# A change to a kernel

A Trainium2 kernel in raw Bass. Each change is traced through the code before it is run; then its result is given, and at the end why.

## The inputs

The reference program's inputs, by name, type and shape:

~~~text
x: float32 [2, 256, 64, 64]
L0_conv_gn_weight: float32 [256]
L0_conv_gn_bias: float32 [256]
L0_conv_qkv_weight: float32 [768, 256]
L0_conv_qkv_bias: float32 [768]
L0_conv_proj_weight: float32 [256, 256]
L0_conv_proj_bias: float32 [256]
L1_conv_gamma0: float32 [256]
L1_conv_beta0: float32 [256]
L1_conv_w0: float32 [256, 256, 3, 3]
L1_conv_gamma1: float32 [256]
L1_conv_beta1: float32 [256]
L1_conv_w1: float32 [256, 256, 3, 3]
~~~

## The kernel

This version passes the check below. Parts that the changes do not touch are left out, as marked.

~~~python
from contextlib import ExitStack
import numpy as np
import concourse.bass as bass
from concourse import mybir
ALU = mybir.AluOpType
ACT = mybir.ActivationFunctionType
F32 = mybir.dt.float32
F16 = mybir.dt.float16
AX = mybir.AxisListType
RMAX = bass.bass_isa.ReduceOp.max
P = 128
B, C, H, W = 2, 256, 64, 64
CB = C // P
HEADS = 4
HD = C // HEADS
GROUPS = 32
N = H * W
TB = 512
NB = N // TB
KT = N // P
QT = TB // P
UNITS = 2 * QT * NB
PBUF = 4
TAPS = 9
# ... lines 25 to 28 left out
SHIFT = 32768.0
RANGE = 4096.0
GN_MAX = float(np.sqrt(C // GROUPS * N))
BN_MAX = float(np.sqrt(B * N))
GW, GB, QKVB, PB, BN0, BN1 = 0, 2, 4, 10, 12, 16
# ... lines 34 to 41 stand in the diff
THREE = [kt for kt in range(15) if kt % 4 in (1, 2)]
def units_of(kt):
    first = 2 * kt + sum(t < kt for t in THREE)
    if kt in THREE:
        return [first], [first + 1], [first + 2]
    return ([first], [], [first + 1]) if first < UNITS else ([], [], [])
NORM_PARTS = {kt: n for n, kt in enumerate((15, 17, 18, 19, 21, 22, 23, 25))}
NP = len(NORM_PARTS)
def adds_until(kt, last):
    if kt in DVE_TILES[last]:
# ... lines 52 to 57 left out
def build(nc, x, qkv_t, proj_t, w0_t, w1_t, par_d, const_d, out):
    x1_d = nc.dram_tensor("x1_scratch", (B, CB, P, N), F32, kind="Internal").ap()
    with ExitStack() as top:
        def sem(name):
            return top.enter_context(nc.semaphore(name))
        def sb(stack, name, shape, dt=F32):
            return stack.enter_context(nc.sbuf_tensor(name, shape, dt))
        ps = top.enter_context(nc.psum_tensor("ps", [P, 8, TB], F32))
        ps_s = ps[:, 0:4, :].rearrange("p (s h) n -> p s h n", s=2)
        ps_max = ps[:, 4:6, :]
        ps_o = ps[:, 6, :]
# ... lines 69 to 75 stand in the diff
        gn_b = sb(top, "gn_b", [P, B * CB])
        bound = sb(top, "bound", [P, 4])
        fscale = sb(top, "fscale", [P, 4])
# ... lines 79 to 81 left out
        conv_scale = sb(top, "conv_scale", [P, 2])
        bn_st = sb(top, "bn_st", [P, CB, B * NB, 6])
        xt = sb(top, "xt", [P, 2, CB, TB])
# ... lines 85 to 102 stand in the diff
            return ctx.enter_context(nc.semaphore(name))
# ... lines 104 to 111 stand in the diff
        mv = sb("mv", [P, B * CB, 2])
        mvg = sb("mvg", [P, B * CB, 2])
# ... lines 114 to 118 left out
        xnb = sb("xnb", [P, CB])
        cbound = sb("cbound", [P, 2, CB])
# ... lines 121 to 142 stand in the diff
            act.dma_start(const[:], const_d).then_inc(const_in, 16)
# ... lines 144 to 165 stand in the diff
        def _(pe):
            mm = nc.tensor.matmul
            pe.wait_ge(wq_abs_ready, 1)
# ... lines 169 to 175 left out
            for m in range(CB):
                for c in range(CB):
# ... lines 178 to 186 stand in the diff
               start=True, stop=True).then_inc(gmean_mm, 1)
            pe.wait_ge(dev_ready, 1)
            mm(g.ps[:, 2, 0:B * CB], const[:, GAVG:GAVG + P], dev[:], start=True, stop=True).then_inc(gdev_mm, 1)
            pe.sem_inc(g.pv_done, 1)
            pe.sem_inc(g.proj_ready, 4)
        @block.vector
        def _(dve):
            steps = [0]
            def step(ins):
                steps[0] += 1
                ins.then_inc(small, 1)
                dve.wait_ge(small, steps[0])
            v = nc.vector
            dve.wait_ge(par_in, 16)
            step(v.scalar_tensor_tensor(out=apar[:], in0=par[:], scalar=-1.0, in1=par[:], op0=ALU.mult, op1=ALU.max))
            v.scalar_tensor_tensor(out=xnb[:], in0=apar[:, GW:GW + 2], scalar=GN_MAX, in1=apar[:, GB:GB + 2],
                                   op0=ALU.mult, op1=ALU.add).then_inc(xnb_ready, 1)
# ... lines 204 to 221 stand in the diff
            step(v.tensor_scalar(g.fscale[:], rb[:], RANGE, None, ALU.mult))
            step(v.tensor_scalar(g.exp_scale[:], g.bound[:, 0:1], g.bound[:, 1:2], 1.0 / (RANGE * RANGE * HD ** 0.5),
# ... lines 224 to 232 stand in the diff
            v.tensor_tensor(dev[:], tmp[:], tmp[:], ALU.mult).then_inc(dev_ready, 1)
            dve.wait_ge(gdev_mm, 1)
            v.scalar_tensor_tensor(out=var[:], in0=g.ps[:, 2, 0:B * CB], scalar=GN_EPS, in1=mvg[:, :, 1],
                                   op0=ALU.add, op1=ALU.add).then_inc(var_ready, 1)
            dve.wait_ge(std_ready, 1)
            step(v.reciprocal(var[:], std[:]))
            for b in range(B):
                s = slice(b * CB, (b + 1) * CB)
                step(v.tensor_tensor(g.gn_a[:, s], var[:, s], par[:, GW:GW + 2], ALU.mult))
# ... lines 242 to 249 stand in the diff
        def sem(name):
            return ctx.enter_context(nc.semaphore(name))
# ... lines 252 to 260 stand in the diff
        acc_pool = sb("acc_pool", [P, 2 * TB])
        tot = sb("tot", [P, 2 * TB])
        o_raw = sb("o_raw", [P, TB])
# ... lines 264 to 280 stand in the diff
        split_done = sem("split_done")
        qlo_done = sem("qlo_done")
# ... lines 283 to 288 left out
        o_copied = sem("o_copied")
        rec_done = sem("rec_done")
        norm_done = sem("norm_done")
# ... lines 292 to 295 left out
        q2_ready = sem("q2_ready")
        out_ready = sem("out_ready")
# ... lines 298 to 339 stand in the diff
                pool.wait_ge(hi_ready, pn * 2 + 1)
                for h in range(2):
                    nc.gpsimd.tensor_tensor(q2[h][own[h], cols(n2 * 2 + s)], y32[own[h], s, 0],
                                            q1[h][own[h], cols(n2 * 2 + s)], ALU.subtract).then_inc(qlo_done, 1)
            def sums(pair, qb, first, last):
                it = pair * NB + qb
                tiles, base = POOL_TILES[last], adds_before(POOL_ADDS, pair, qb)
                for n in range(1, POOL_ADDS[last] + 1):
                    pool.wait_ge(exp_done, it * KT + (tiles[n] + 1))
# ... lines 349 to 363 left out
            with pool.Fori(0, B) as b:
                with pool.Fori(0, 2) as hp:
# ... lines 366 to 368 left out
                    pair = b * 2 + hp
# ... lines 370 to 374 left out
        def _(act):
            def project(b, hp, n2, s):
                pn = (b * 2 + hp) * NB + n2 * 2 + s
                for j, dst in enumerate((q1, k1)):
                    act.wait_ge(g.proj_ready, 4 + pn * 3 + j + 1)
                    if j:
                        act.wait_ge(split_done, SPLITS * (pn + 1))
                    else:
                        act.wait_ge(qlo_done, 2 + 2 * pn)
                    nc.scalar.activation(y32[:, s, j], g.ps_s[:, s, j], ACT.Identity,
                                         bias=pair_bias[:, j:j + 1],
                                         scale=g.fscale[:, j:j + 1]).then_inc(y_ready, 1)
                    act.wait_ge(y_ready, 4 + pn * 2 + (j + 1))
                    for h in range(2):
                        last = nc.scalar.activation(dst[h][own[h], cols(n2 * 2 + s)], y32[own[h], s, j], ACT.Copy)
                    if j:
                        for h in range(2):
                            last = nc.scalar.activation(k2[h][own[h], cols(n2 * 2 + s)], y32[own[h], s, j], ACT.Copy)
                    last.then_inc(hi_ready, 1)
            def softmax(pair, qb, first, last=False):
                it = pair * NB + qb
                for kt in range(KT):
                    act.wait_ge(s_ready, it * KT + (kt + 1))
                    if kt >= PBUF or not first:
# ... lines 399 to 402 left out
                        act.wait_ge(adder, adds_before(adds, pair, qb) + n)
                    nc.scalar.activation(prob[:, kt % PBUF], g.ps_s[:, kt % 2].rearrange("p h n -> p (h n)"),
                                         ACT.Exp, scale=g.exp_scale[:]).then_inc(exp_done, 1)
                act.wait_ge(g.pv_done, 1 + it * KT + KT)
                if not first:
                    act.wait_ge(norm_done, it * NP)
                nc.scalar.activation(o_raw[:], g.ps_o, ACT.Copy).then_inc(o_copied, 1)
            act.sem_inc(split_done, 2 * SPLITS)
            act.sem_inc(y_ready, 4)
# ... lines 412 to 421 stand in the diff
                            project(b, hp, n2, s)
                    softmax(b * 2 + hp, 0, True)
# ... lines 424 to 436 stand in the diff
                    for c in range(CB):
                        last = mm(g.ps_s[:, s, j], wst[:, c, j, :], xn[:, s, c, :], start=(c == 0), stop=(c == CB - 1))
                    last.then_inc(g.proj_ready, 1)
# ... lines 440 to 445 stand in the diff
                                  start=(c == 0), stop=(c == CB - 1))
                    if maxima and t == 1:
                        first_maxima(it0, n2 - 1, s, [4, 5])
                last.then_inc(g.proj_ready, 1)
                if maxima:
                    first_maxima(it0, n2 - 1, s, [6, 7])
            def first_maxima(it, n2, s, units):
                if units[0] == 0:
                    pe.wait_ge(split_done, SPLITS * (it + n2 * 2 + s + 3))
                for n in units:
                    h, t = n // QT, n % QT
                    pe.wait_ge(mx_used, 1 + it * UNITS + (n2 * 2 + s) * (2 * QT) + n)
# ... lines 458 to 491 left out
            def query_block(it, pair, qb, first, with_max):
                pe.wait_ge(q2_ready, (it + 1) * 2)
                for kt in range(KT):
# ... lines 495 to 509 left out
                    if kt == 5 and not first:
                        column_sums(pair, qb - 1, False)
                    if kt == 29 and with_max:
                        if not first:
# ... lines 514 to 519 stand in the diff
                    it0 = pair * NB
                    for s in range(2):
                        project(b, hp, 0, s, False)
                    with pe.Fori(1, NB // 2) as n2:
                        for s in range(2):
                            project(b, hp, n2, s, True)
                    for s in range(2):
# ... lines 527 to 533 stand in the diff
                        query_block(it0 + qb, pair, qb, False, True)
# ... lines 535 to 549 stand in the diff
            dve.sem_inc(v_copied, 2)
            dve.sem_inc(mx_used, 2)
# ... lines 552 to 558 stand in the diff
                dve.wait_ge(g.proj_ready, 1 + pn * 3)
                for c in range(CB):
                    i = bass.ds(b * CB + c, 1)
                    v.tensor_scalar(xn[:, s, c], xt[:, s, c], g.gn_a[:, i], g.gn_b[:, i],
                                    ALU.mult, ALU.add).then_inc(xn_ready, 1)
                dve.wait_ge(xn_ready, (pn + 1) * CB)
                dve.sem_inc(g.x_used, 1)
            def split_q(b, hp, n2, s):
                pn = (b * 2 + hp) * NB + n2 * 2 + s
                here = cols(n2 * 2 + s)
                dve.wait_ge(g.pv_done, 1 + (b * 2 + hp) * (NB * KT))
# ... lines 570 to 589 left out
            def project_step(b, hp, n2, s, last=False):
                it0 = (b * 2 + hp) * NB
                before, after = (n2 - 1 + s, 1 - s), (n2 + s, 1 - s)
# ... lines 593 to 611 left out
            def write_max_rows(it, qb):
                dve.wait_ge(m_rows, it + 1)
                for h in range(2):
                    s0 = other[h].start
# ... lines 616 to 628 left out
            def query_block(it, pair, hp, qb, first, with_max):
                adds, tiles, base = 0, DVE_TILES[not with_max], adds_before(DVE_ADDS, pair, qb)
                for kt in range(KT + 1):
# ... lines 632 to 634 left out
                    if kt - 1 in tiles:
# ... lines 636 to 640 left out
                        else:
                            dve.wait_ge(sum_ready if first else tot_ready,
# ... lines 643 to 650 left out
                        write_max_rows(it + 1, qb + 1)
            with dve.Fori(0, B) as b:
# ... lines 653 to 663 stand in the diff
                            project_step(b, hp, n2, s)
                    project_step(b, hp, NB // 2 - 1, 0)
                    project_step(b, hp, NB // 2 - 1, 1, True)
                    split_q(b, hp, NB // 2 - 1, 1)
                    split_k(b, hp, NB // 2 - 1, 1)
                    copy_v(b, hp, NB // 2 - 1, 1)
# ... lines 670 to 676 stand in the diff
                        query_block(it0 + qb, pair, hp, qb, False, True)
                    query_block(it0 + (NB - 1), pair, hp, NB - 1, False, False)
                    normalize(it0 + (NB - 1), hp, NB - 1, 0, 1)
                with dve.Fori(0, NB // 2) as n2:
                    for s in range(2):
# ... lines 682 to 688 stand in the diff
                                                   scalar=g.proj_bias[:, m:m + 1], in1=xt[:, s, m],
                                                   op0=ALU.add, op1=ALU.add).then_inc(x1_ready, 1)
                        dve.wait_ge(x1_ready, (nn + 3) * CB)
                        for m in range(CB):
# ... lines 693 to 700 stand in the diff
            return ctx.enter_context(nc.semaphore(name))
        def sb(name, shape, dt=F32):
            return ctx.enter_context(nc.sbuf_tensor(name, shape, dt))
# ... lines 704 to 710 stand in the diff
        brs = sb("brs", [P, CB])
        btmp = sb("btmp", [P, CB])
# ... lines 713 to 717 left out
        relu_done = sem("relu_done")
        hi_done, lo_done = sem("hi_done"), sem("lo_done")
# ... lines 720 to 726 stand in the diff
        @block.sync
        def _(sp):
            def load(l, b, n2, s):
                xl = X0 + (l * B + b) * NB + n2 * 2 + s
# ... lines 731 to 750 stand in the diff
                for c in range(CB):
                    nc.gpsimd.memset(a[:, c, :, 0, :], 0.0).then_inc(border, 1)
# ... lines 753 to 756 left out
        def _(act):
            def relu(l, b, n2, s):
                t = (l * B + b) * NB + n2 * 2 + s
                if l == 0:
                    act.wait_ge(g.x_in[s], 16 * (X0 // 2 + b * (NB // 2) + n2 + 1))
                act.wait_ge(lo_done, 1 + t)
                for c in range(CB):
                    src = xt[:, s, c] if l == 0 else hid[:, c, bass.ds(b, 1), cols(n2 * 2 + s)].rearrange(
                        "p b n -> p (b n)")
                    nc.scalar.activation(y32[:, s, c], src, ACT.Relu, bias=bn_b[:, l, c:c + 1],
                                         scale=bn_a[:, l, c:c + 1]).then_inc(relu_done, 1)
                if l == 0:
                    act.wait_ge(relu_done, (t + 1) * CB)
                    act.sem_inc(g.x_used, 1)
            def evacuate(b, n):
                for m in range(CB):
                    act.wait_ge(conv_ready, (b * NB + n) * CB + (m + 1))
                    nc.scalar.activation(hid[:, m, bass.ds(b, 1), cols(n)].rearrange("p b n -> p (b n)"),
                                         g.ps[:, m, :], ACT.Copy, scale=g.conv_scale[:, 0:1]).then_inc(g.conv_evac, 1)
            act.sem_inc(lo_done, 2)
            for l in range(2):
# ... lines 778 to 793 stand in the diff
            def conv(l, b, n, last_rows):
                t = (l * B + b) * NB + n
                pe.wait_ge(lo_done, 2 + t + (1 if last_rows else 2))
                for m in range(CB):
                    pe.wait_ge(g.conv_evac, t * CB + m + 1)
                    k = 0
                    for c in range(CB):
                        for tap in range(TAPS):
# ... lines 802 to 808 stand in the diff
                    last.then_inc(conv_ready, 1)
# ... lines 810 to 815 stand in the diff
                    conv(l, b, NB - 1, True)
        @block.vector
        def _(dve):
            v = nc.vector
            steps = [0]
            def step(ins):
                steps[0] += 1
                ins.then_inc(small, 1)
# ... lines 824 to 829 stand in the diff
                dve.wait_ge(bstd_ready, l + 1)
                step(v.reciprocal(brs[:], bstd[:]))
                step(v.tensor_tensor(btmp[:], brs[:], par[:, col:col + 2], ALU.mult))
# ... lines 833 to 835 left out
                v.tensor_scalar(bn_b[:, l, :], btmp[:], g.fscale[:, 2 + l:3 + l], None, ALU.mult).then_inc(bn_ready, 1)
            def split(l, b, n2, s):
                t = (l * B + b) * NB + n2 * 2 + s
                dve.wait_ge(relu_done, (t + 1) * CB)
                for c in range(CB):
                    hi, lo = (a[:, c, bass.ds(b, 1), bass.ds((n2 * 2 + s) * ROWS + 1, ROWS), 1:W + 1].rearrange(
                        "p b r w -> p (b r) w") for a in (a_hi, a_lo))
                    y = y32[:, s, c].rearrange("p (r w) -> p r w", r=ROWS)
                    v.tensor_copy(hi, y).then_inc(hi_done, 1)
                    dve.wait_ge(hi_done, t * CB + (c + 1))
                    last = v.tensor_tensor(lo, y, hi, ALU.subtract)
                last.then_inc(lo_done, 1)
            def stats(b, n):
                for m in range(CB):
                    dve.wait_ge(g.conv_evac, 2 + (b * NB + n) * CB + (m + 1))
                    v.bn_stats(g.bn_st[:, m, bass.ds(b * NB + n, 1), :].rearrange("p a s -> p (a s)"),
                               hid[:, m, bass.ds(b, 1), cols(n)].rearrange("p b n -> p (b n)")).then_inc(hid_stats, 1)
# ... lines 853 to 859 stand in the diff
                                           in1=xt[:, s, m], op0=ALU.mult, op1=ALU.add).then_inc(ot_ready, 1)
# ... lines 861 to 875 stand in the diff
                            if l == 0:
                                stats(b, n2 * 2 + s)
# ... lines 878 to 883 stand in the diff
                            finish(b, NB // 2 - 1, s)
# ... lines 885 to 915 left out
~~~

## The check

Each version is built for the chip and then run in the instruction-level simulator with its race detector on. The run must end, and the outputs must be finite and agree with the reference within bounds. A version can fail by a data race, a semaphore race, a deadlock, NaN or inf, wrong values, a read of memory that it has not written, or a refusal by the build. The simulator fills memory that was never written with NaN and refuses most reads of bytes that still belong to an earlier tile.

## Change 1, to the kernel above

~~~diff
--- before.py
+++ after.py
@@ -34,8 +34,8 @@
 NPAR = 20
 IDENT, GAVG, MASK = 0, P, 2 * P
 NCONST = 2 * P + TB
-DVE_TILES = {False: [kt for kt in range(KT) if kt % 4 == 3], True: [kt for kt in range(KT) if kt % 2]}
-POOL_TILES = {last: [kt for kt in range(KT) if kt not in DVE_TILES[last]] for last in (False, True)}
+POOL_TILES = {False: [kt for kt in range(KT) if kt % 4 != 3], True: [0, 1] + list(range(6, KT - 4, 3))}
+DVE_TILES = {last: [kt for kt in range(KT) if kt not in POOL_TILES[last]] for last in (False, True)}
 DVE_ADDS = {last: len(DVE_TILES[last]) for last in (False, True)}
 POOL_ADDS = {last: len(POOL_TILES[last]) - 1 for last in (False, True)}
 SPLITS = 4
@@ -69,7 +69,11 @@
         ps_misc = ps[:, 7, :]
         par = sb(top, "par", [P, NPAR])
         const = sb(top, "const", [P, NCONST])
-        signs = [sb(top, f"signs{i}", [P, CB, TAPS, C], F16) for i in range(2)]
+        signs0 = sb(top, "signs0", [P, CB, TAPS, C], F16)
+        wf = sb(top, "wf", [P, TAPS * C])
+        wsum = sb(top, "wsum", [P, 2, CB])
+        wst = sb(top, "wst", [P, CB, 3, P])
+        y_tile = sb(top, "y_tile", [P, 2, CB, TB])
         proj_w = sb(top, "proj_w", [P, CB, C])
         ones = sb(top, "ones", [P, P])
         gn_a = sb(top, "gn_a", [P, B * CB])
@@ -85,18 +89,35 @@
         y32 = sb(top, "y32", [P, 2, 2, TB])
         x_used = sem("x_used")
         x_in = [sem("x_in0"), sem("x_in1")]
+        y_out = [sem("y_out0"), sem("y_out1")]
         pv_done = sem("pv_done")
         proj_ready = sem("proj_ready")
         conv_evac = sem("conv_evac")
+        w_staged = sem("w_staged")
+        wf_in, sign_done, wsum_ready = sem("wf_in"), sem("sign_done"), sem("wsum_ready")
         g = Shared()
         g.ps, g.ps_s, g.ps_max, g.ps_o, g.ps_misc, g.par, g.const = ps, ps_s, ps_max, ps_o, ps_misc, par, const
-        g.signs, g.proj_w, g.ones, g.gn_a, g.gn_b, g.bound, g.fscale = signs, proj_w, ones, gn_a, gn_b, bound, fscale
+        g.signs0, g.wf, g.wsum, g.wst, g.y_tile = signs0, wf, wsum, wst, y_tile
+        g.y_out, g.w_staged, g.wf_in, g.sign_done, g.wsum_ready = y_out, w_staged, wf_in, sign_done, wsum_ready
+        g.proj_w, g.ones, g.gn_a, g.gn_b, g.bound, g.fscale = proj_w, ones, gn_a, gn_b, bound, fscale
         g.exp_scale, g.qk_bias, g.proj_bias, g.conv_scale, g.bn_st, g.xt, g.y32 = exp_scale, qk_bias, proj_bias, conv_scale, bn_st, xt, y32
         g.x_used, g.x_in, g.pv_done, g.proj_ready, g.conv_evac = x_used, x_in, pv_done, proj_ready, conv_evac
-        prologue(nc, x, qkv_t, proj_t, w0_t, w1_t, par_d, const_d, g)
-        attention(nc, x, qkv_t, x1_d, g)
-        convolutions(nc, x1_d, out, g)
-def prologue(nc, x, qkv_t, proj_t, w0_t, w1_t, par_d, const_d, g):
+        with ExitStack() as first:
+            g.own = [slice(0, HD), slice(HD, P)]
+            g.other = [slice(HD, P), slice(0, HD)]
+            g.k2 = [sb(first, f"k2{h}", [P, N], F16) for h in "ab"]
+            g.q2 = [sb(first, f"q2{h}", [P, N], F16) for h in "ab"]
+            prologue(nc, x, qkv_t, proj_t, w0_t, par_d, const_d, g)
+            attention(nc, x, qkv_t, w0_t, x1_d, g)
+        convolutions(nc, x1_d, w1_t, out, g)
+def sign_weights(nc, act, g, signs, layer, c):
+    act.wait_ge(g.wf_in, 16 * (c + (layer * CB + 1)))
+    nc.scalar.activation(signs[:, bass.ds(c, 1)].rearrange("p c t o -> p (c t o)"), g.wf[:],
+                         ACT.Sign).then_inc(g.sign_done, 1)
+    act.wait_ge(g.sign_done, c + (layer * CB + 1))
+    nc.scalar.activation(g.wf[:], g.wf[:], ACT.Abs,
+                         accum_out=g.wsum[:, layer, bass.ds(c, 1)]).then_inc(g.wsum_ready, 1)
+def prologue(nc, x, qkv_t, proj_t, w0_t, par_d, const_d, g):
     par, const, ones = g.par, g.const, g.ones
     with ExitStack() as ctx:
         def sem(name):
@@ -104,8 +125,6 @@
         def sb(name, shape, dt=F32):
             return ctx.enter_context(nc.sbuf_tensor(name, shape, dt))
         xf = sb("xf", [P, B * CB, N])
-        wf = [sb(f"wf{i}", [P, CB * TAPS * C]) for i in range(2)]
-        wabs = sb("wabs", [P, CB * TAPS * C])
         wq = sb("wq", [P, 2, CB, 3, P])
         wq_abs = sb("wq_abs", [P, 2, CB, 3, P])
         gn_st = sb("gn_st", [P, B * CB, NB, 6])
@@ -121,22 +140,24 @@
         qkb = sb("qkb", [P, 4])
         loc = sb("loc", [P, 4])
         rb = sb("rb", [P, 4])
-        wsum = sb("wsum", [P, 2])
-        esum = sb("esum", [P, 2])
         par_in, const_in, wq_in, proj_in = sem("par_in"), sem("const_in"), sem("wq_in"), sem("proj_in")
-        w_in = [sem("w0_in"), sem("w1_in")]
         xf_in = [sem(f"xf_in{i}") for i in range(B * CB)]
         small = sem("small")
-        ones_set = sem("ones_set")
-        wq_abs_ready, std_ready, wsum_ready = sem("wq_abs_ready"), sem("std_ready"), sem("wsum_ready")
+        wq_abs_ready, std_ready = sem("wq_abs_ready"), sem("std_ready")
         xnb_ready, mv_ready, dev_ready, var_ready = sem("xnb_ready"), sem("mv_ready"), sem("dev_ready"), sem("var_ready")
         loc_ready, bound_ready = sem("loc_ready"), sem("bound_ready")
-        small_mm, gmean_mm, gdev_mm, wsum_mm = sem("small_mm"), sem("gmean_mm"), sem("gdev_mm"), sem("wsum_mm")
+        pool_set = sem("pool_set")
+        small_mm, gmean_mm, gdev_mm = sem("small_mm"), sem("gmean_mm"), sem("gdev_mm")
         block = ctx.enter_context(nc.Block())
         @block.sync
         def _(sp):
             for i in range(B * CB):
                 sp.dma_start(xf[:, i, :], x[i // CB, i % CB]).then_inc(xf_in[i], 16)
+            for s in range(2):
+                sp.dma_start(g.xt[:, s], x[0, :, :, s * TB:(s + 1) * TB].rearrange("c p n -> p c n")).then_inc(
+                    g.x_in[s], 16)
+            sp.dma_start(g.wst[:].rearrange("p c j o -> p (c j o)"), qkv_t[0]).then_inc(g.w_staged, 16)
+            sp.dma_start(g.wf[:], w0_t[0]).then_inc(g.wf_in, 16)
         @block.scalar
         def _(act):
             act.dma_start(par[:], par_d).then_inc(par_in, 16)
@@ -144,22 +165,22 @@
             act.dma_start(wq[:].rearrange("p h c j o -> p h (c j o)"),
                           qkv_t.rearrange("h p n -> p h n")).then_inc(wq_in, 16)
             act.dma_start(g.proj_w[:], proj_t.rearrange("c p o -> p c o")).then_inc(proj_in, 16)
-            for i, w in enumerate((w0_t, w1_t)):
-                act.dma_start(wf[i][:].rearrange("p (c n) -> p c n", c=CB),
-                              w.rearrange("c p n -> p c n")).then_inc(w_in[i], 16)
             act.wait_ge(wq_in, 16)
             nc.scalar.activation(wq_abs[:], wq[:], ACT.Abs).then_inc(wq_abs_ready, 1)
-            for i in range(2):
-                act.wait_ge(w_in[i], 16)
-                nc.scalar.activation(g.signs[i][:].rearrange("p c t o -> p (c t o)"), wf[i][:], ACT.Sign)
-                if i:
-                    act.wait_ge(wsum_ready, 1)
-                nc.scalar.activation(wabs[:], wf[i][:], ACT.Abs, accum_out=wsum[:, i:i + 1]).then_inc(wsum_ready, 1)
             act.wait_ge(var_ready, 1)
             nc.scalar.activation(std[:], var[:], ACT.Sqrt).then_inc(std_ready, 1)
         @block.gpsimd
         def _(pool):
-            nc.gpsimd.memset(ones[:], 1.0).then_inc(ones_set, 1)
+            nc.gpsimd.memset(ones[:], 1.0).then_inc(pool_set, 1)
+            pool.wait_ge(pool_set, 1)
+            for h in range(2):
+                nc.gpsimd.memset(g.q2[h][g.other[h], :], 0.0).then_inc(pool_set, 1)
+                nc.gpsimd.memset(g.k2[h][g.other[h], :], 0.0).then_inc(pool_set, 1)
+            pool.wait_ge(pool_set, 5)
+            for h in range(2):
+                s0 = g.other[h].start
+                nc.gpsimd.memset(g.k2[h][s0:s0 + QT, :], SHIFT).then_inc(pool_set, 1)
+            pool.wait_ge(pool_set, 7)
             pool.wait_ge(loc_ready, 1)
             nc.gpsimd.partition_all_reduce(g.bound[:], loc[:], P, RMAX).then_inc(bound_ready, 1)
         @block.tensor
@@ -178,9 +199,6 @@
                     last = mm(g.ps_misc[:, 4 + m:5 + m], g.proj_w[:, c, m * P:(m + 1) * P],
                               par[:, QKVB + 4 + c:QKVB + 5 + c], start=(c == 0), stop=(c == CB - 1))
             last.then_inc(small_mm, 1)
-            pe.wait_ge(wsum_ready, 2)
-            pe.wait_ge(ones_set, 1)
-            mm(g.ps[:, 0, 0:2], ones[:], wsum[:], start=True, stop=True).then_inc(wsum_mm, 1)
             pe.wait_ge(const_in, 16)
             pe.wait_ge(mv_ready, 1)
             mm(g.ps[:, 1, 0:2 * B * CB], const[:, GAVG:GAVG + P], mv[:].rearrange("p a b -> p (a b)"),
@@ -204,18 +222,20 @@
             bn = apar[:, BN0:BN0 + 8].rearrange("p (l k c) -> p l k c", l=2, k=2)
             step(v.scalar_tensor_tensor(out=cbound[:], in0=bn[:, :, 0, :], scalar=BN_MAX, in1=bn[:, :, 1, :],
                                         op0=ALU.mult, op1=ALU.add))
+            def stats(i):
+                dve.wait_ge(xf_in[i], 16)
+                for n in range(NB):
+                    last = v.bn_stats(gn_st[:, i, n, :], xf[:, i, n * TB:(n + 1) * TB])
+                step(last)
+                return v.bn_aggr(mv[:, i, :], gn_st[:, i].rearrange("p n s -> p (n s)"))
+            stats(0)
+            stats(1)
             dve.wait_ge(small_mm, 1)
             step(v.tensor_tensor(qkb[:], g.ps_misc[:, 0:4], apar[:, QKVB:QKVB + 4], ALU.add))
             step(v.tensor_tensor(g.proj_bias[:], g.ps_misc[:, 4:6], par[:, PB:PB + 2], ALU.add))
             step(v.tensor_reduce(loc[:, 0:2], qkb[:].rearrange("p (j h) -> p j h", j=2), AX.X, ALU.max))
             v.tensor_reduce(loc[:, 2:4], cbound[:], AX.X, ALU.max).then_inc(loc_ready, 1)
-            for i in range(B * CB):
-                dve.wait_ge(xf_in[i], 16)
-                for n in range(NB):
-                    last = v.bn_stats(gn_st[:, i, n, :], xf[:, i, n * TB:(n + 1) * TB])
-                step(last)
-                last = v.bn_aggr(mv[:, i, :], gn_st[:, i].rearrange("p n s -> p (n s)"))
-            last.then_inc(mv_ready, 1)
+            stats(2)
             dve.wait_ge(bound_ready, 1)
             step(v.tensor_scalar(g.bound[:], g.bound[:], 1e-6, None, ALU.max))
             step(v.reciprocal(rb[:], g.bound[:]))
@@ -224,9 +244,7 @@
                                  ALU.mult, ALU.mult))
             step(v.tensor_scalar(g.qk_bias[:, 0:2], par[:, QKVB:QKVB + 2], g.fscale[:, 0:1], None, ALU.mult))
             step(v.tensor_scalar(g.qk_bias[:, 2:4], par[:, QKVB + 2:QKVB + 4], g.fscale[:, 1:2], None, ALU.mult))
-            dve.wait_ge(wsum_mm, 1)
-            step(v.tensor_scalar(esum[:], g.ps[:, 0, 0:2], 1.0 / (C * C * TAPS * RANGE), None, ALU.mult))
-            step(v.tensor_tensor(g.conv_scale[:], esum[:], g.bound[:, 2:4], ALU.mult))
+            stats(3).then_inc(mv_ready, 1)
             dve.wait_ge(gmean_mm, 1)
             step(v.tensor_copy(mvg[:].rearrange("p a b -> p (a b)"), g.ps[:, 1, 0:2 * B * CB]))
             step(v.tensor_tensor(tmp[:], mv[:, :, 0], mvg[:, :, 0], ALU.subtract))
@@ -242,8 +260,9 @@
                 step(v.tensor_tensor(tmp[:, s], mvg[:, s, 0], g.gn_a[:, s], ALU.mult))
                 step(v.tensor_tensor(g.gn_b[:, s], par[:, GB:GB + 2], tmp[:, s], ALU.subtract))
             dve.sem_inc(g.x_used, 2)
-def attention(nc, x, qkv_t, x1_d, g):
-    xt, y32 = g.xt, g.y32
+def attention(nc, x, qkv_t, w0_t, x1_d, g):
+    xt, y32, wst, x1t = g.xt, g.y32, g.wst, g.y_tile
+    k2, q2, own, other = g.k2, g.q2, g.own, g.other
     ident = g.const[:, IDENT:IDENT + P]
     mask = g.const[0:QT, MASK:MASK + TB].rearrange("p (a n) -> p a n", a=QT)
     with ExitStack() as ctx:
@@ -252,9 +271,7 @@
         def sb(name, shape, dt=F32):
             return ctx.enter_context(nc.sbuf_tensor(name, shape, dt))
         k1 = [sb(f"k1{h}", [P, N], F16) for h in "ab"]
-        k2 = [sb(f"k2{h}", [P, N], F16) for h in "ab"]
         q1 = [sb(f"q1{h}", [P, N], F16) for h in "ab"]
-        q2 = [sb(f"q2{h}", [P, N], F16) for h in "ab"]
         vals = sb("vals", [P, KT, P])
         prob = sb("prob", [P, PBUF, 2 * TB])
         acc_dve = sb("acc_dve", [P, 2 * TB])
@@ -264,17 +281,12 @@
         rec = sb("rec", [P, TB])
         o_all = sb("o_all", [P, CB, N])
         xn = sb("xn", [P, 2, CB, TB])
-        wst = sb("wst", [P, CB, 3, P])
         pair_bias = sb("pair_bias", [P, 2])
+        pair_gn = sb("pair_gn", [P, 2, CB])
         m_part = sb("m_part", [P, UNITS])
         m_max = sb("m_max", [P, 2 * QT])
         m_neg = sb("m_neg", [P, 2 * QT])
-        x1t = sb("x1t", [P, 2, CB, TB])
         ps_v = [g.ps_o, g.ps_misc]
-        own = [slice(0, HD), slice(HD, P)]
-        other = [slice(HD, P), slice(0, HD)]
-        fixed_rows = sem("fixed_rows")
-        w_staged = sem("w_staged")
         xn_ready = sem("xn_ready")
         y_ready = sem("y_ready")
         hi_ready = sem("hi_ready")
@@ -298,42 +310,38 @@
         x1_ready = sem("x1_ready")
         bias_ready = sem("bias_ready")
         x1_used = sem("x1_used")
-        x1_out = [sem("x1_out0"), sem("x1_out1")]
         block = ctx.enter_context(nc.Block())
         def cols(i, n=TB):
             return bass.ds(i * n, n)
         @block.sync
         def _(sp):
-            with sp.Fori(0, B) as b:
-                with sp.Fori(0, 2) as hp:
-                    sp.wait_ge(g.proj_ready, 4 + (b * 2 + hp) * (3 * NB))
-                    sp.dma_start(wst[:].rearrange("p c j o -> p (c j o)"), qkv_t[bass.ds(hp, 1)].rearrange(
-                        "h p n -> (h p) n")).then_inc(w_staged, 16)
-                    with sp.Fori(0, NB // 2) as n2:
+            def load(src, b, n, s, used):
+                sp.wait_ge(g.x_used, used)
+                sp.dma_start(xt[:, s], src[b, :, :, cols(n)].rearrange("c p n -> p c n")).then_inc(g.x_in[s], 16)
+            for b in range(B):
+                for hp in range(3):
+                    before = (b * 3 + hp) * NB
+                    with sp.Fori(1, NB // 2) as n2:
                         for s in range(2):
-                            sp.wait_ge(g.x_used, 1 + s + b * 24 + hp * 8 + n2 * 2)
-                            sp.dma_start(xt[:, s], x[bass.ds(b, 1), :, :, cols(n2 * 2 + s)].rearrange(
-                                "b c p n -> p (b c) n")).then_inc(g.x_in[s], 16)
-                with sp.Fori(0, NB // 2) as n2:
-                    for s in range(2):
-                        sp.wait_ge(g.x_used, 17 + s + b * 24 + n2 * 2)
-                        sp.dma_start(xt[:, s], x[bass.ds(b, 1), :, :, cols(n2 * 2 + s)].rearrange(
-                            "b c p n -> p (b c) n")).then_inc(g.x_in[s], 16)
-                    for s in range(2):
-                        sp.wait_ge(x1_ready, (b * NB + n2 * 2 + s + 3) * CB)
-                        sp.dma_start(x1_d[bass.ds(b, 1), :, :, cols(n2 * 2 + s)].rearrange("b c p n -> p (b c) n"),
-                                     x1t[:, s]).then_inc(x1_out[s], 16)
-            for s in range(2):
-                sp.wait_ge(x1_out[s], 16 + 16 * B * NB // 2)
+                            load(x, b, n2 * 2 + s, s, n2 * 2 + (1 + s + before))
+                    if hp == 2 and b < B - 1:
+                        sp.wait_ge(g.wsum_ready, b + 1)
+                        sp.dma_start(g.wf[:], w0_t[b + 1]).then_inc(g.wf_in, 16)
+                    for s in range(2):
+                        if hp < 2:
+                            load(x, b, s, s, 1 + s + before + NB)
+                        elif b < B - 1:
+                            load(x, b + 1, s, s, 1 + s + before + NB)
+                        else:
+                            sp.wait_ge(g.y_out[s], 16 + 16 * NB // 2)
+                            load(x1_d, 0, s, s, 1 + s + before + NB)
+                    pair = b * 2 + hp
+                    if hp < 2 and pair < B * 2 - 1:
+                        sp.wait_ge(g.proj_ready, 4 + (pair + 1) * (3 * NB))
+                        sp.dma_start(wst[:].rearrange("p c j o -> p (c j o)"),
+                                     qkv_t[1 - hp]).then_inc(g.w_staged, 16)
         @block.gpsimd
         def _(pool):
-            for h in range(2):
-                nc.gpsimd.memset(q2[h][other[h], :], 0.0).then_inc(fixed_rows, 1)
-                nc.gpsimd.memset(k2[h][other[h], :], 0.0).then_inc(fixed_rows, 1)
-            pool.wait_ge(fixed_rows, 4)
-            for h in range(2):
-                s0 = other[h].start
-                nc.gpsimd.memset(k2[h][s0:s0 + QT, :], SHIFT).then_inc(fixed_rows, 1)
             def split(b, hp, n2, s):
                 pn = (b * 2 + hp) * NB + n2 * 2 + s
                 pool.wait_ge(g.pv_done, 1 + (b * 2 + hp) * (NB * KT))
@@ -412,10 +420,22 @@
             with act.Fori(0, B) as b:
                 with act.Fori(0, 2) as hp:
                     it0 = (b * 2 + hp) * NB
+                    for j, gn in enumerate((g.gn_a, g.gn_b)):
+                        nc.scalar.activation(pair_gn[:, j], gn[:, bass.ds(b * CB, CB)], ACT.Copy)
                     for j in range(2):
                         last = nc.scalar.activation(pair_bias[:, j:j + 1], g.qk_bias[:, bass.ds(hp + 2 * j, 1)], ACT.Copy)
                     last.then_inc(bias_ready, 1)
                     act.wait_ge(bias_ready, b * 2 + hp + 1)
+                    for s in range(2):
+                        act.wait_ge(g.x_in[s], 16 * (b * 12 + hp * 4 + 1))
+                        act.wait_ge(g.proj_ready, 1 + 3 * (it0 + s))
+                        for c in range(CB):
+                            nc.scalar.activation(xn[:, s, c], xt[:, s, c], ACT.Identity, bias=pair_gn[:, 1, c:c + 1],
+                                                 scale=pair_gn[:, 0, c:c + 1]).then_inc(xn_ready, 1)
+                        act.wait_ge(xn_ready, (it0 + s + 1) * CB)
+                        if s == 0:
+                            act.wait_ge(g.x_used, 2 + b * (3 * NB) + hp * NB)
+                        act.sem_inc(g.x_used, 1)
                     act.wait_ge(g.pv_done, 1 + it0 * KT)
                     with act.Fori(0, NB // 2) as n2:
                         for s in range(2):
@@ -424,13 +444,19 @@
                     with act.Fori(1, NB - 1) as qb:
                         softmax(b * 2 + hp, qb, False)
                     softmax(b * 2 + hp, NB - 1, False, True)
+                sign_weights(nc, act, g, g.signs0, 0, b)
+                with act.Fori(0, NB // 2) as n2:
+                    for s in range(2):
+                        act.wait_ge(x1_ready, (b * NB + n2 * 2 + s + 3) * CB)
+                        act.dma_start(x1_d[bass.ds(b, 1), :, :, cols(n2 * 2 + s)].rearrange("b c p n -> p (b c) n"),
+                                      x1t[:, s]).then_inc(g.y_out[s], 16)
         @block.tensor
         def _(pe):
             mm = nc.tensor.matmul
             def project(b, hp, n2, s, maxima):
                 it0 = (b * 2 + hp) * NB
                 pn = it0 + n2 * 2 + s
-                pe.wait_ge(w_staged, 16 * (b * 2 + hp + 1))
+                pe.wait_ge(g.w_staged, 16 * (b * 2 + hp + 1))
                 pe.wait_ge(xn_ready, (pn + 1) * CB)
                 pe.wait_ge(y_ready, 2 + pn * 2)
                 for j in range(2):
@@ -440,6 +466,8 @@
                     if maxima:
                         first_maxima(it0, n2 - 1, s, [2 * j, 2 * j + 1])
                 pe.wait_ge(v_copied, 1 + pn)
+                if not maxima:
+                    pe.wait_ge(norm_done if s else o_copied, it0 * NP if s else it0)
                 for t in range(QT):
                     for c in range(CB):
                         last = mm(ps_v[s][:, t * P:(t + 1) * P], xn[:, s, c, t * P:(t + 1) * P], wst[:, c, 2, :],
@@ -514,6 +542,14 @@
                             pe.wait_ge(norm_done, it * NP)
                         max_rows(it + 1)
                 values(it, KT - 1, first)
+            def output_projection(b, n2, s, later):
+                pe.wait_ge(norm_done, b * (2 * NB * NP) + (2 * NB - later) * NP)
+                pe.wait_ge(x1_ready, (b * NB + n2 * 2 + s + 1) * CB)
+                for m in range(CB):
+                    for c in range(CB):
+                        last = mm(g.ps_s[:, s, m], g.proj_w[:, c, m * P:(m + 1) * P],
+                                  o_all[:, c, cols(n2 * 2 + s)], start=(c == 0), stop=(c == CB - 1))
+                last.then_inc(out_ready, 1)
             with pe.Fori(0, B) as b:
                 with pe.Fori(0, 2) as hp:
                     pair = b * 2 + hp
@@ -527,7 +563,6 @@
                         first_maxima(it0, NB // 2 - 1, s, range(2 * QT))
                     pe.wait_ge(qlo_done, 4 + 2 * (it0 + NB))
                     pe.wait_ge(v_copied, 2 + it0 + NB)
-                    pe.wait_ge(fixed_rows, 6)
                     max_rows(it0)
                     query_block(it0, pair, 0, True, True)
                     with pe.Fori(1, NB - 1) as qb:
@@ -535,15 +570,11 @@
                     query_block(it0 + (NB - 1), pair, NB - 1, False, False)
                     pe.wait_ge(norm_done, (it0 + (NB - 1)) * NP)
                     column_sums(pair, NB - 1, True)
-                with pe.Fori(0, NB // 2) as n2:
-                    for s in range(2):
-                        pe.wait_ge(norm_done, (b + 1) * (2 * NB * NP))
-                        pe.wait_ge(x1_ready, (b * NB + n2 * 2 + s + 1) * CB)
-                        for m in range(CB):
-                            for c in range(CB):
-                                last = mm(g.ps_s[:, s, m], g.proj_w[:, c, m * P:(m + 1) * P],
-                                          o_all[:, c, cols(n2 * 2 + s)], start=(c == 0), stop=(c == CB - 1))
-                        last.then_inc(out_ready, 1)
+                with pe.Fori(0, NB // 2 - 1) as n2:
+                    for s in range(2):
+                        output_projection(b, n2, s, 1)
+                output_projection(b, NB // 2 - 1, 0, 1)
+                output_projection(b, NB // 2 - 1, 1, 0)
         @block.vector
         def _(dve):
             v = nc.vector
@@ -552,7 +583,7 @@
             dve.sem_inc(x1_ready, 2 * CB)
             dve.sem_inc(x1_used, 2 * CB)
             for s in range(2):
-                dve.sem_inc(x1_out[s], 16)
+                dve.sem_inc(g.y_out[s], 16)
             def project(b, hp, n2, s):
                 pn = (b * 2 + hp) * NB + n2 * 2 + s
                 dve.wait_ge(g.x_in[s], 16 * (b * 12 + hp * 4 + n2 + 1))
@@ -653,11 +684,10 @@
                 with dve.Fori(0, 2) as hp:
                     pair = b * 2 + hp
                     it0 = pair * NB
-                    project(b, hp, 0, 0)
-                    project(b, hp, 0, 1)
                     split_q(b, hp, 0, 0)
                     split_k(b, hp, 0, 0)
                     copy_v(b, hp, 0, 0)
+                    dve.wait_ge(g.x_used, 4 + b * (3 * NB) + hp * NB)
                     project(b, hp, 1, 0)
                     with dve.Fori(1, NB // 2 - 1) as n2:
                         for s in range(2):
@@ -670,7 +700,6 @@
                     for s in range(2):
                         first_maxima(it0, NB // 2 - 1, s, range(2 * QT))
                     negate_max(it0)
-                    dve.wait_ge(fixed_rows, 6)
                     write_max_rows(it0, 0)
                     query_block(it0, pair, hp, 0, True, True)
                     with dve.Fori(1, NB - 1) as qb:
@@ -682,7 +711,7 @@
                         nn = b * NB + n2 * 2 + s
                         dve.wait_ge(out_ready, nn + 1)
                         dve.wait_ge(g.x_in[s], 16 * (b * 12 + 8 + n2 + 1))
-                        dve.wait_ge(x1_out[s], 16 * (b * (NB // 2) + n2 + 1))
+                        dve.wait_ge(g.y_out[s], 16 * (b * (NB // 2) + n2 + 1))
                         dve.wait_ge(x1_used, (nn + 1) * CB)
                         for m in range(CB):
                             v.scalar_tensor_tensor(out=x1t[:, s, m], in0=g.ps_s[:, s, m],
@@ -693,8 +722,8 @@
                             v.bn_stats(g.bn_st[:, m, bass.ds(nn, 1), :].rearrange("p a s -> p (a s)"),
                                        x1t[:, s, m]).then_inc(x1_used, 1)
                         dve.sem_inc(g.x_used, 1)
-def convolutions(nc, x1_d, out, g):
-    xt, y32 = g.xt, g.y32
+def convolutions(nc, x1_d, w1_t, out, g):
+    xt, y32, ot = g.xt, g.y32, g.y_tile
     X0 = B * 3 * NB
     with ExitStack() as ctx:
         def sem(name):
@@ -704,7 +733,9 @@
         a_hi = sb("a_hi", [P, CB, B, PW, PW], F16)
         a_lo = sb("a_lo", [P, CB, B, PW, PW], F16)
         hid = sb("hid", [P, CB, B, N])
-        ot = sb("ot", [P, 2, CB, TB])
+        signs1 = sb("signs1", [P, CB, TAPS, C], F16)
+        signs = (g.signs0, signs1)
+        wmean = sb("wmean", [P, 1])
         bmv = sb("bmv", [P, CB, 2])
         bvar = sb("bvar", [P, CB])
         bstd = sb("bstd", [P, CB])
@@ -720,7 +751,7 @@
         conv_ready = sem("conv_ready")
         hid_stats = sem("hid_stats")
         ot_ready = sem("ot_ready")
-        out_done = [sem("out_done0"), sem("out_done1")]
+        wsum_mm, scale_ready = sem("wsum_mm"), sem("scale_ready")
         block = ctx.enter_context(nc.Block())
         def cols(n):
             return bass.ds(n * TB, TB)
@@ -731,20 +762,27 @@
                 sp.wait_ge(g.x_used, 1 + xl)
                 sp.dma_start(xt[:, s], x1_d[bass.ds(b, 1), :, :, cols(n2 * 2 + s)].rearrange(
                     "b c p n -> p (b c) n")).then_inc(g.x_in[s], 16)
+            def load_weights(c):
+                sp.wait_ge(g.wsum_ready, CB + c)
+                sp.dma_start(g.wf[:], w1_t[c]).then_inc(g.wf_in, 16)
+            for b in range(B):
+                if b:
+                    for s in range(2):
+                        sp.wait_ge(g.y_out[s], 16 + 16 * B * NB // 2)
+                with sp.Fori(0 if b else 1, NB // 2) as n2:
+                    for s in range(2):
+                        load(0, b, n2, s)
+                load_weights(b)
             with sp.Fori(0, B) as b:
                 with sp.Fori(0, NB // 2) as n2:
                     for s in range(2):
-                        load(0, b, n2, s)
-            with sp.Fori(0, B) as b:
-                with sp.Fori(0, NB // 2) as n2:
-                    for s in range(2):
                         load(1, b, n2, s)
                     for s in range(2):
                         sp.wait_ge(ot_ready, (b * NB + n2 * 2 + s + 1) * CB)
                         sp.dma_start(out[bass.ds(b, 1), :, :, cols(n2 * 2 + s)].rearrange("b c p n -> p (b c) n"),
-                                     ot[:, s]).then_inc(out_done[s], 16)
+                                     ot[:, s]).then_inc(g.y_out[s], 16)
             for s in range(2):
-                sp.wait_ge(out_done[s], 16 + 16 * B * NB // 2)
+                sp.wait_ge(g.y_out[s], 16 + 16 * 2 * B * NB // 2)
         @block.gpsimd
         def _(pool):
             for a in (a_hi, a_lo):
@@ -778,16 +816,22 @@
                 act.wait_ge(bvar_ready, l + 1)
                 nc.scalar.activation(bstd[:], bvar[:], ACT.Sqrt).then_inc(bstd_ready, 1)
                 act.wait_ge(bn_ready, l + 1)
-                with act.Fori(0, B) as b:
-                    for s in range(2):
-                        relu(l, b, 0, s)
+                act.wait_ge(scale_ready, l + 1)
+                for b in range(B):
+                    if b == 0:
+                        for s in range(2):
+                            relu(l, b, 0, s)
                     with act.Fori(0, NB // 2 - 1) as n2:
                         for s in range(2):
                             relu(l, b, n2 + 1, s)
                             if l == 0:
                                 evacuate(b, n2 * 2 + s)
                     if l == 0:
-                        for s in range(2):
+                        sign_weights(nc, act, g, signs1, 1, b)
+                    for s in range(2):
+                        if b < B - 1:
+                            relu(l, b + 1, 0, s)
+                        if l == 0:
                             evacuate(b, NB - 2 + s)
         @block.tensor
         def _(pe):
@@ -802,7 +846,7 @@
                             for a in (a_hi, a_lo):
                                 rows = bass.ds(n * ROWS + tap // 3, ROWS)
                                 last = nc.tensor.matmul(
-                                    g.ps[:, m, :], g.signs[l][:, c, tap, m * P:(m + 1) * P],
+                                    g.ps[:, m, :], signs[l][:, c, tap, m * P:(m + 1) * P],
                                     a[:, c, bass.ds(b, 1), rows, tap % 3:tap % 3 + W].rearrange("p b r w -> p (b r) w"),
                                     start=(k == 0), stop=(k == CB * TAPS * 2 - 1))
                                 k += 1
@@ -810,6 +854,11 @@
             pe.sem_inc(g.conv_evac, 2)
             pe.wait_ge(border, 8 * CB)
             for l in range(2):
+                pe.wait_ge(g.wsum_ready, (l + 1) * CB)
+                for c in range(CB):
+                    last = nc.tensor.matmul(g.ps[:, 2 + l, 0:1], g.ones[:], g.wsum[:, l, c:c + 1],
+                                            start=(c == 0), stop=(c == CB - 1))
+                last.then_inc(wsum_mm, 1)
                 with pe.Fori(0, B) as b:
                     with pe.Fori(0, NB - 1) as n:
                         conv(l, b, n, False)
@@ -824,6 +873,10 @@
                 dve.wait_ge(small, steps[0])
             def batch_norm(l):
                 par, col = g.par, (BN0, BN1)[l]
+                dve.wait_ge(wsum_mm, l + 1)
+                step(v.tensor_scalar(wmean[:], g.ps[:, 2 + l, 0:1], 1.0 / (C * C * TAPS * RANGE), None, ALU.mult))
+                v.tensor_tensor(g.conv_scale[:, l:l + 1], wmean[:], g.bound[:, 2 + l:3 + l],
+                                ALU.mult).then_inc(scale_ready, 1)
                 for m in range(CB):
                     step(v.bn_aggr(bmv[:, m, :], g.bn_st[:, m].rearrange("p n s -> p (n s)")))
                 v.tensor_scalar(bvar[:], bmv[:, :, 1], BN_EPS, None, ALU.add).then_inc(bvar_ready, 1)
@@ -853,7 +906,7 @@
             def finish(b, n2, s):
                 t = b * NB + n2 * 2 + s
                 dve.wait_ge(g.x_in[s], 16 * ((X0 + B * NB) // 2 + b * (NB // 2) + n2 + 1))
-                dve.wait_ge(out_done[s], 16 * (b * (NB // 2) + n2 + 1))
+                dve.wait_ge(g.y_out[s], 16 * ((B + b) * (NB // 2) + n2 + 1))
                 for m in range(CB):
                     dve.wait_ge(conv_ready, (B * NB + t) * CB + (m + 1))
                     v.scalar_tensor_tensor(out=ot[:, s, m], in0=g.ps[:, m, :], scalar=g.conv_scale[:, 1:2],
@@ -861,15 +914,14 @@
                     dve.wait_ge(ot_ready, t * CB + (m + 1))
                     dve.sem_inc(g.conv_evac, 1)
                 dve.sem_inc(g.x_used, 1)
-            for s in range(2):
-                dve.sem_inc(out_done[s], 16)
             for l in range(2):
                 if l:
                     dve.wait_ge(hid_stats, B * NB * CB)
                 batch_norm(l)
-                with dve.Fori(0, B) as b:
-                    for s in range(2):
-                        split(l, b, 0, s)
+                for b in range(B):
+                    if b == 0:
+                        for s in range(2):
+                            split(l, b, 0, s)
                     with dve.Fori(0, NB // 2 - 1) as n2:
                         for s in range(2):
                             split(l, b, n2 + 1, s)
@@ -878,6 +930,8 @@
                             else:
                                 finish(b, n2, s)
                     for s in range(2):
+                        if b < B - 1:
+                            split(l, b + 1, 0, s)
                         if l == 0:
                             stats(b, NB - 2 + s)
                         else:
~~~

### Trace

1. Hunks in order.
- Tile tables: `POOL_TILES[True]` becomes 0, 1, 6, 9, 12, 15, 18, 21, 24, 27, and DVE takes the rest.
- Buffers: `signs[2]` becomes `signs0` plus `wf`. `wst` and `y_tile` move to the top. `k2` and `q2` go in an outer stack.
- New shared semaphores are `y_out`, `w_staged`, `wf_in`, `sign_done`, `wsum_ready`; new helper `sign_weights`.
- Prologue: weights leave, SP prefetches `xt`, `wst`, `wf`, Pool does the fixed rows, and group-norm stats are interleaved.
- Attention: SP load order is rewritten. ACT makes `xn` for blocks 0 and 1, signs layer-0 weights and issues x1 stores. PE gains two waits and a split output projection.
- Convolutions: `signs1`, weight sums in banks 2 and 3, `ot = y_tile`, and image b+1's first blocks pulled earlier.

2. Space. Attention previously held `signs` at 18432 B. Now `signs0` 9216 plus `wf` 9216 is the same. `wst` (3072) and `y_tile` (8192) replace equal local tiles.
Top is about 52,700 B: 18432+3072+8192+const 3072+proj_w 2048+ones 512+bn_st 768+xt 8192+y32 8192 and small ones. `k2`/`q2` add 32768.
Attention adds `k1`/`q1` 32768, `vals` 16384, `prob` 16384, accumulators and `tot` 12288, `o_raw`/`rec` 4096, `o_all` 32768, `xn` 8192, small 344. The sum is about 208,700 B against about 208 KiB, the trn2 limit given by the Trainium skill's SBUF page. Growth is only `wsum` and `pair_gn`, 16 B each, so it fits.
Convolutions: 52,700 + 69,696 + 65,536 + 9,216, about 197 kB, fits.

3. Tile tables. False is unchanged: 24 Pool tiles, 8 DVE. True gives 10 Pool tiles (9 adds) and 22 DVE adds. Pool starts with tiles 0 and 1 in both cases. DVE's first tile stands alone under `DVE_ADDS = len(...)`. Do the last four slots stay safe when the next pair's `softmax(..., True)` skips adder waits? Tiles 28 to 31 are now all DVE's, and the new pair's scores need DVE's `split_q`/`split_k` after its last normalize. The bodies of `adds_until` and `sums` are left out; nothing printed ties them to the old parity.

4. Does `x_used` still count? The prologue gives 2. ACT adds two to reach 4, DVE waits 4 before `project(b, hp, 1, 0)`, and blocks 2 to 7 reach 10. SP at n2=1 waits 3 and 4: slot users 0 and 1. The next pair's prefetch waits 9 and 10. ACT then needs `2 + b*24 + hp*8` = 10 before its next increment, so DVE's last is ordered first. For hp=2, SP waits 17, 18, then 19 onward; for b=1 ACT waits 26. The two incrementing engines never overlap.

5. `x_in[s]`: one load in the prologue, then four per (b, hp), gives 25 per slot, including x1 block 0. ACT's waits 16*(b*12+hp*4+1) match, and `relu` waits 16*(24+1) first. Each load follows release of its slot, so no two share a semaphore in flight.

6. `xn` from ACT. The slot's previous user is project it0+s-2; after it `proj_ready` is 4+3(it0+s-1) = 1+3(it0+s), the value waited. `pair_gn` is covered by `bias_ready`, raised on the later activation of ACT's FIFO, and waited. `xn_ready` increments by ACT come after the previous softmax, which depended on every earlier DVE projection. DVE's next ones follow its wait on `x_used`.

7. Can PE now start a pair's projection before DVE finishes the old one? `ps_s`: ACT writes `xn` only after its last exp. For b=1, ACT first waits `x1_ready` up to (7+3)*2=20, so DVE has read every output projection. `ps_o`: PE waits `o_copied` >= it0. `ps_misc`: PE waits `norm_done` >= it0*NP. `vals` and `q1` sit behind `pv_done`. The projection's earlier start is closed by these.

8. `wst`: the prologue stages head pair 0. SP waits `proj_ready` 4+24(pair+1), then loads `qkv_t[1 - hp]`: 1, 0, 1. PE waits 16, 32, 48, 64. Correct.

9. Output projection. `later=1` waits all but the last block's parts. Blocks 0 to 6 read only normalized columns; block 7 uses `later=0`. `ps_s` is free because the last values need every exp.

10. Fixed rows. `pool_set` goes 1, 5, 7, with overlapping memsets separated by the wait at 5. They lie in an earlier Block on tiles that outlive it, and Pool waits for 7 before its reduction, which DVE's end needs. The removed `fixed_rows` waits are covered.

11. `y_out`. Initial 16; four stores per image per slot. DVE waits 16(b*4+n2+1) before overwriting `x1t`, so stores are serial. SP waits 80 before reading x1 image 0, and 144 before image 1. `finish` waits 144 for its first `ot` write. The final wait 272 = 16+128+128. DMA completion is judged by full counts, as the Trainium skill's DMA page requires.

12. Weights. Layer 0: `wf_in` 16 and 32; SP reloads `wf` after `wsum_ready` 1. Layer 1: SP waits 2 and 3, ACT waits 48 and 64. `Abs` in place waits `sign_done`, and the sum follows the signs, so PE's `wsum_ready` (l+1)*2 covers signs too. PE sums land in banks 2 and 3, while convolutions use 0 and 1: no collision. `conv_scale` reaches ACT through `scale_ready`; DVE's own use follows later `step` waits.

13. Deadlock in the convolutions? ACT for b=0: relus to block 7, sign 0, relu 8, evacuate 6, relu 9, evacuate 7. Relu 8 needs `lo_done` 9: splits 0 to 6, done. DVE: split 8, stats 6, split 9, stats 7, the same order. Convolution 6 needs splits 0 to 7. SP's `load_weights(1)` follows image 1's loads and needs only sign 0; ACT's sign 1 comes after those relus. Progress holds.
In attention, SP's wait for `wsum_ready` 1 precedes image 1's loads, and ACT signs right after softmax, depending on neither. The cycle does not close.

14. Stats reorder: `mv_ready` rides on `stats(3)`'s aggregate, behind the earlier aggregates on DVE with `step` waits in between; `mv` is then complete.

15. Weighing: no fault found. The riskiest new access is PE's early projection into `ps_misc` and `ps_o`, closed by `pe.wait_ge(norm_done if s else o_copied, ...)`. What remains uncertain is the left-out tile-count code. Forecast: the version passes.

Verdict before the run: it passes the check (chance of passing: 79 in 100).

### Result

The version passed the check.

## Why change 1 passed

A near version failed with a semaphore race:

~~~text
SemaphoreRace: Activation (I-1026) increments semaphore 100:x_used from 26 to 27 and is not ordered after SP (I-320)'s wait for it >= 26, which can be met by DVE (I-5835) (incremented it to 26) and also by this update: on hardware the wait may pass after either.
~~~

From that version to this one:

~~~diff
--- before.py
+++ after.py
@@ -434,4 +434,6 @@
                                                  scale=pair_gn[:, 0, c:c + 1]).then_inc(xn_ready, 1)
                         act.wait_ge(xn_ready, (it0 + s + 1) * CB)
+                        if s == 0:
+                            act.wait_ge(g.x_used, 2 + b * (3 * NB) + hp * NB)
                         act.sem_inc(g.x_used, 1)
                     act.wait_ge(g.pv_done, 1 + it0 * KT)
@@ -686,5 +688,5 @@
                     split_k(b, hp, 0, 0)
                     copy_v(b, hp, 0, 0)
-                    dve.wait_ge(xn_ready, (it0 + 2) * CB)
+                    dve.wait_ge(g.x_used, 4 + b * (3 * NB) + hp * NB)
                     project(b, hp, 1, 0)
                     with dve.Fori(1, NB // 2 - 1) as n2:
~~~

The place most easily broken is `x_used`, now raised by both ACT and DVE while SP counts it to release `xt` slots. The deciding rule: an update that could also meet a wait must be ordered after that wait, or after the increments that the wait counted.

After image 0 the counter is 2 + 24 = 26, and DVE's last output-projection block takes it from 25 to 26. SP waits 25 and 26 before loading image 1's blocks 0 and 1. The slot-0 load needs only 25, so its `x_in` can release ACT while DVE is still short of 26. ACT's earlier wait for `x1_ready` at 20 does not help, because DVE then waits on `x1_ready`, runs `bn_stats`, and only afterwards raises `x_used`.

The near version lacked `act.wait_ge(g.x_used, 2 + b * (3 * NB) + hp * NB)`, and the message names ACT's step from 26 to 27 against SP's wait for 26. With it, ACT raises the counter only after DVE's own increment.

The second differing line, `dve.wait_ge(g.x_used, 4 + b * (3 * NB) + hp * NB)`, waits for the count that ACT's two increments reach. No run shows that half alone. Before the change DVE alone raised `x_used` in attention.

On a chip. No chip run of this version is shown, and a pass in the simulator leaves that open.

The trace in hindsight. The forecast was right. Step 4 decided it: it counts the waits 9 and 10, then 26 for image 1, and closes with both guards, so "The two incrementing engines never overlap" holds.

Recounted and agreeing: 25 loads per slot, 272 on `y_out`, 20 on `x1_ready`, 10 and 22 tiles in the last block.

Step 15 ranked the early `ps_misc` projection as riskiest, while the near failure lay in step 4's counter. Step 3 rested on left-out lines (`adds_until`, `sums`). The pass settles, for the simulator only, its doubt about the new tile tables.

To carry over. When a change gives a counting semaphore a second incrementing engine, check at each hand-over that every engine's next increment is ordered after the other's last increment on that same semaphore, or after each wait that it could also meet; a wait on a neighbouring semaphore that is raised earlier does not give that order.
